# A change to a kernel

A Trainium2 kernel in raw Bass. Each change is traced through the code before it is run; then its result is given, and at the end why.

## The inputs

From the reference program:

~~~python
kernel_name = 'mk_decoder_postln_d1_seqx_r8_7f6edc'
~~~

The reference program's inputs, by name, type and shape:

~~~text
x: float32 [8, 256, 128]
ctx_1024: float32 [8, 512, 128]
L0_attn_W_DKV: float32 [128, 32]
L0_attn_W_UK: float32 [32, 128]
L0_attn_W_UV: float32 [32, 128]
L0_attn_W_UQ: float32 [128, 128]
L0_attn_W_O: float32 [128, 128]
L0_xattn_w_q: float32 [128, 128]
L0_xattn_w_k: float32 [128, 128]
L0_xattn_w_v: float32 [128, 128]
L0_xattn_w_o: float32 [128, 128]
L0_ffn_Wg: float32 [128, 8]
L0_ffn_W1: float32 [8, 128, 256]
L0_ffn_W2: float32 [8, 256, 128]
~~~

## The kernel

This version passes the check below.

~~~python
from contextlib import ExitStack
import concourse.bass as bass
from concourse import mybir
F32 = mybir.dt.float32
F32R = mybir.dt.float32r
BF16 = mybir.dt.bfloat16
ALU = mybir.AluOpType
ACT = mybir.ActivationFunctionType
AX = mybir.AxisListType
P = 128
B, T, D = 8, 256, 128
TC = 512
H, HD = 16, 8
E, HID = 8, 256
QT = T // P
NT = B * QT
SCALE = float(HD) ** -0.5
LN_EPS = 1e-5
TOPW_EPS = 1e-8
GATE = 17
MASKED = -1e30
KV = 512
VW = 32
ROW_M = 4 * HD
class Phase:
    def __init__(self, n, causal, keys, batches_per_step, ahead, item0, unit0, bank0, step0, batch0):
        self.n, self.causal, self.keys = n, causal, keys
        self.KC = keys // P
        self.bps = batches_per_step
        self.ahead = ahead
        self.G = 4 * batches_per_step
        self.S = B // batches_per_step
        self.UH = 2 if causal else 1
        self.UN = 4 // self.UH
        self.MB = 4 if causal else 8
        self.item0, self.unit0, self.bank0, self.step0, self.batch0 = item0, unit0, bank0, step0, batch0
        self.qcols = T * batches_per_step
        self.slots = 4
        self.x0 = self.x1 = 0
    def item(self, i, j):
        return i * self.G + (self.item0 + j)
    def units(self, i, j):
        return i * (self.G * self.UN) + (self.unit0 + j * self.UN)
    def banks(self, i, j):
        return i * (self.G * self.MB) + (self.bank0 + j * self.MB)
    def later(self, i, j, less, main, nxt):
        t = j + self.ahead - less
        if t < self.G:
            return (self, i, t) if main else None
        if nxt is self:
            return self, i, t
        if nxt is not None and j + nxt.ahead - less >= self.G:
            return nxt, 0, j + nxt.ahead - less - self.G
        return None
    def earlier(self, i, j, back, main, prev):
        if j >= back:
            return (self, i, j - back) if main else None
        if prev is self:
            return self, i, j - back
        return (prev, prev.S - 1, j - back + prev.G) if prev else None
    def events(self, i, j, hh, main, nxt, prev):
        ev = []
        if hh == 0:
            t = self.later(i, j, 1, main, nxt)
            if t:
                ev.append(("max_T",) + t)
        if hh == 1:
            t = self.earlier(i, j, 2, main, prev)
            if t:
                ev.append(("U_T",) + t)
        if nxt:
            for name, at in (("K", (0, 1)), ("Q", (0, 3)), ("V", (2, 3))):
                if (j, hh) == at:
                    ev.append((name, nxt) + ((i, 1) if nxt is self else (0, 0)))
        for after, slot, name in ((2, 3, "ctx_T"), (3, 2, "out_proj"), (4, 3, "x_T")):
            t = self.earlier(i, j, after, main, prev)
            if t and hh == slot and t[2] % 4 == 3:
                ev.append((name,) + t)
        return ev
    def count(self, main, nxt, prev):
        return sum(len(self.events(0, j, hh, main, nxt, prev)) for j in range(self.G) for hh in range(4))
    def x_start(self, i):
        if isinstance(i, int) and i == -1:
            return self.x0 - self.count(False, self, None)
        if isinstance(i, int) and i == 0:
            return self.x0
        full = self.count(True, self, self)
        if isinstance(i, int) and i == self.S:
            return self.x1 + full * (self.S - 2) + self.count(True, None, self)
        return i * full + (self.x1 - full)
    def slots_of_step(self, i, main, nxt, prev):
        x, n = self.x_start(i), 0
        for j in range(self.G):
            for hh in range(4):
                evs = []
                for ev in self.events(i, j, hh, main, nxt, prev):
                    evs.append(ev + (x + n,))
                    n += 1
                yield j, hh, evs
def run_steps(eng, first, second, step, peel=1):
    step(first, -1, False, first, None)
    step(first, 0, True, first, None)
    with eng.Fori(1, first.S - 1) as i:
        step(first, i, True, first, first)
    step(first, first.S - 1, True, second, first)
    step(second, 0, True, second, first)
    with eng.Fori(1, second.S - peel) as i:
        step(second, i, True, second, second)
    for i in range(second.S - peel, second.S - 1):
        step(second, i, True, second, second)
    step(second, second.S - 1, True, None, second)
    step(second, second.S, False, None, second)
def run_blocks(eng, block):
    block(0)
    with eng.Fori(1, 4) as tb:
        block(tb)
def wait(eng, sem, value):
    if not isinstance(value, int) or value > 0:
        eng.wait_ge(sem, value)
def decoder_layer(nc, x_tok_d, kvT_d, wdkvT_d, wuk_d, wuv_d, self_wq_d, self_wo_d,
                  cross_wq_d, cross_wk_d, cross_wv_d, cross_wo_d, wg_d, w1_d, w2_d, out_d):
    SELF = Phase(0, True, T, 2, 3, 0, 0, 0, 0, 0)
    items, units, banks = B * 4, B * 4 * SELF.UN, B * 4 * SELF.MB
    CROSS = Phase(1, False, TC, 1, 2, items, units, banks, SELF.S, B)
    SELF.x0 = 1 + SELF.count(False, SELF, None)
    SELF.x1 = SELF.x0 + SELF.count(True, SELF, None)
    CROSS.x0 = SELF.x_start(SELF.S - 1) + SELF.count(True, CROSS, SELF)
    CROSS.x1 = CROSS.x0 + CROSS.count(True, CROSS, SELF)
    XN = CROSS.x_start(CROSS.S) + CROSS.count(False, None, CROSS)
    ALL_UNITS, ALL_BANKS = units + B * 4 * CROSS.UN, banks + B * 4 * CROSS.MB
    ctx = ExitStack()
    with ctx:
        def sb(name, shape, dt=F32):
            return ctx.enter_context(nc.sbuf_tensor(name, shape, dt))
        def pb(name, shape):
            return ctx.enter_context(nc.psum_tensor(name, shape, F32))
        def sem(name):
            return ctx.enter_context(nc.semaphore(name))
        x_tok = sb("x_tok", [P, NT, D])
        xT = sb("xT", [P, B * T])
        kvT = sb("kvT", [P, KV])
        w_self = sb("w_self", [P, 4, D])
        w_cross = sb("w_cross", [P, 4, D])
        w_lat = sb("w_lat", [32, 3, D])
        w_gate = sb("w_gate", [P, E])
        w1 = sb("w1", [P, E, HID])
        w2 = sb("w2", [P, E, 2, D])
        ident = sb("ident", [P, P])
        ident_b = sb("ident_b", [P, P], BF16)
        mask_b = sb("mask_b", [P, P], BF16)
        k_parts = sb("k_parts", [P, 2, KV], F32R)
        q_parts = sb("q_parts", [P, 2, KV], F32R)
        k_stack = sb("k_stack", [P, 8192], F32R)
        q_stack = sb("q_stack", [P, 8192], F32R)
        probs = sb("probs", [P, 2, 4096])
        v_new = sb("v_new", [P, KV // P, D])
        v_aug = sb("v_aug", [P, KV // P, H, VW])
        mx = sb("mx", [P, 2, QT, 4])
        mx_row = sb("mx_row", [4, 2, T], F32R)
        u_sb = sb("u_sb", [P, T])
        rden = sb("rden", [P, QT, 4])
        ctxn = sb("ctxn", [P, QT, D])
        ctxT = sb("ctxT", [P, T])
        y_sb = sb("y_sb", [P, 4, D])
        xn = sb("xn", [P, QT, D])
        stats = sb("stats", [P, 4, 6])
        mv = sb("mv", [P, 4, 2])
        rstd = sb("rstd", [P, 4])
        minus_half = sb("minus_half", [P, 4])
        relu = sb("relu", [P, 2, 2, 512])
        act2 = sb("act2", [P, 2, 2, 512])
        lg_sb = sb("lg_sb", [E, 512])
        lmax = sb("lmax", [P, 4])
        lsub = sb("lsub", [P, 4, E])
        lexp = sb("lexp", [P, 4, E])
        lsum = sb("lsum", [P, 4])
        lrec = sb("lrec", [P, 4])
        gp = sb("gp", [P, 4, 2 * E])
        top = sb("top", [P, 4, E])
        rest = sb("rest", [P, 4, 2 * E])
        comb = sb("comb", [P, 4, E])
        acc = sb("acc", [P, 4, D])
        res = sb("res", [P, 4, D])
        ps_s = pb("ps_s", [P, 2, 1024])
        ps_m = pb("ps_m", [P, 2, 512])
        ps_u = pb("ps_u", [P, 512])
        ps_x = pb("ps_x", [P, 512])
        k_scr = [nc.dram_tensor("k_scr_s", (SELF.S, 4, P, KV), F32).ap(),
                 nc.dram_tensor("k_scr_c", (CROSS.S, 4, P, KV), F32).ap()]
        q_scr = [nc.dram_tensor("q_scr_s", (SELF.S, 4, P, SELF.qcols), F32).ap(),
                 nc.dram_tensor("q_scr_c", (CROSS.S, 4, P, CROSS.qcols), F32).ap()]
        kv_loaded = sem("kv_loaded")
        taken = sem("taken")
        x_loaded = sem("x_loaded")
        lat_loaded = sem("lat_loaded")
        w_loaded = sem("w_loaded")
        ffn_loaded = sem("ffn_loaded")
        init_done = sem("init_done")
        q_stack_zero = sem("q_stack_zero")
        const_done = sem("const_done")
        qk_done = sem("qk_done")
        exp_done = sem("exp_done")
        masked = sem("masked")
        max_done = sem("max_done")
        max_read = sem("max_read")
        q_row_zero = sem("q_row_zero")
        mx_loaded = [sem(f"mx_loaded{p}") for p in range(2)]
        pv_done = sem("pv_done")
        u_read = sem("u_read")
        x_full = sem("x_full")
        x_read = sem("x_read")
        hi_done = sem("hi_done")
        spilled = sem("spilled")
        stack_loaded = [[sem(f"stack{n}_{s}") for s in range(ph.slots)] for n, ph in enumerate((SELF, CROSS))]
        v_spread = sem("v_spread")
        rden_done = sem("rden_done")
        ln_chain = sem("ln_chain")
        mv_ready = sem("mv_ready")
        rstd_chain = sem("rstd_chain")
        x_new = sem("x_new")
        lg_done, lg_read, lt_done, lt_sub, lt_exp = (sem("lg_done"), sem("lg_read"), sem("lt_done"),
                                                     sem("lt_sub"), sem("lt_exp"))
        gate_chain = sem("gate_chain")
        h_done, relu_done, sq_done = sem("h_done"), sem("relu_done"), sem("sq_done")
        y_done, acc_chain = sem("y_done"), sem("acc_chain")
        fin_chain, fin_mv, fin_rstd = sem("fin_chain"), sem("fin_mv"), sem("fin_rstd")
        fin_done = sem("fin_done")
        stored = sem("stored")
        def apart(eng):
            eng.sem_inc(taken, 1)
        W = {SELF: w_self, CROSS: w_cross}
        def k_view(ph, slot_item, hh):
            n = (4 * slot_item + hh) * ph.keys
            return k_stack[:, n:n + ph.keys]
        def q_view(ph, slot_item, hh, q0=0, q1=T):
            n = (4 * slot_item + hh) * T
            return q_stack[:, n + q0:n + q1]
        block = ctx.enter_context(nc.Block())
        @block.sync
        def _(sp):
            sp.dma_start(w_lat[:, 0, :], wdkvT_d).then_inc(lat_loaded, 16)
            sp.dma_start(w_lat[:, 1, :], wuk_d).then_inc(lat_loaded, 16)
            sp.dma_start(w_lat[:, 2, :], wuv_d).then_inc(lat_loaded, 16)
            sp.dma_start(kvT[:, :], kvT_d[0]).then_inc(kv_loaded, 16)
            def step(ph, i, main, nxt, prev):
                for j, hh, evs in ph.slots_of_step(i, main, nxt, prev):
                    for name, eph, ei, arg, x in evs:
                        if name == "max_T":
                            sp.wait_ge(x_read, x + 1)
                            c = (arg % eph.G) * 4 * T
                            sp.dma_start(q_stack[ROW_M:ROW_M + 1, c:c + 4 * T].bitcast(F32),
                                         mx_row[:, arg % 2, :].bitcast(F32)).then_inc(mx_loaded[arg % 2], 16)
                        if name in ("K", "Q"):
                            sp.wait_ge(x_read, x + 1)
                            apart(sp)
                            scr = (k_scr if name == "K" else q_scr)[eph.n][ei + arg]
                            parts, cols = (k_parts, KV) if name == "K" else (q_parts, eph.qcols)
                            order = "(rep hl) p k -> rep p hl k" if name == "K" else "(hl rep) p k -> rep p hl k"
                            dst = scr.rearrange(order, rep=2)
                            for rep in range(2):
                                sp.dma_start(dst[rep], parts[:, :, 0:cols].bitcast(F32)).then_inc(spilled, 16)
                        if name == "V" and not (eph is CROSS and isinstance(ei, int) and ei + arg == CROSS.S - 1):
                            sp.wait_ge(x_full, x + 1)
                            apart(sp)
                            sp.dma_start(kvT[:, :], kvT_d[ei + (arg + eph.step0 + 1)]).then_inc(kv_loaded, 16)
                    per = ph.G // ph.slots
                    if hh == 3 and nxt and j % per == per - 1:
                        slot = j // per
                        if main:
                            sp.wait_ge(qk_done, ph.units(i, j + 1))
                            apart(sp)
                        elif slot == 0:
                            sp.wait_ge(const_done, 1)
                            sp.wait_ge(q_stack_zero, 1)
                        nph, ni = (ph, i + 1) if nxt is ph else (nxt, 0)
                        sp.wait_ge(spilled, (i + (2 + ph.step0)) * (16 * 4))
                        apart(sp)
                        for scr, stack, width in ((k_scr, k_stack, nph.keys), (q_scr, q_stack, T)):
                            if nph is SELF:
                                bb, h0 = slot // 2, (slot % 2) * 8
                                cols = 8 * width
                                src = scr[0][ni].rearrange("r (d h) k -> (r d) h k", d=HD)\
                                    [:, h0:h0 + 8, bb * width:(bb + 1) * width]
                            else:
                                cols = 4 * width
                                src = scr[1][ni, :, 32 * slot:32 * slot + 32, :]\
                                    .rearrange("r (d h) k -> r d (h k)", d=HD)
                            sp.dma_start(stack[0:4 * HD, slot * cols:(slot + 1) * cols].bitcast(F32), src)\
                              .then_inc(stack_loaded[nph.n][slot], 16)
            run_steps(sp, SELF, CROSS, step, 2)
            out_v = out_d.rearrange("(b t p) d -> b p t d", t=4, p=P)
            with sp.Fori(0, 4) as tb:
                sp.wait_ge(fin_done, tb * 4 + 4)
                apart(sp)
                sp.dma_start(out_v[tb], res[:, :, :]).then_inc(stored, 16)
            sp.wait_ge(stored, 16 * 4)
        @block.gpsimd
        def _(pool):
            pool.memset(ident[:, :], 0.0).then_inc(init_done, 1)
            pool.memset(ident_b[:, :], 0.0).then_inc(init_done, 1)
            pool.memset(mask_b[:, :], 0.0).then_inc(init_done, 1)
            pool.memset(k_stack[:, :].bitcast(F32), 0.0).then_inc(init_done, 1)
            pool.memset(v_aug[:, :, :, :].rearrange("p a b c -> p (a b c)"), 0.0).then_inc(init_done, 1)
            pool.wait_ge(init_done, 5)
            for m in (ident, ident_b):
                pool.affine_select(out=m[:, :], in_=m[:, :], compare_op=ALU.not_equal, fill=1.0, base=0,
                                   pattern=[[-1, P]], channel_multiplier=1).then_inc(init_done, 1)
            pool.affine_select(out=mask_b[:, :], in_=mask_b[:, :], compare_op=ALU.is_ge, fill=MASKED, base=0,
                               pattern=[[-1, P]], channel_multiplier=1).then_inc(init_done, 1)
            pool.memset(v_aug[:, :, :, HD:HD + 1].rearrange("p a b c -> p (a b c)"), 1.0).then_inc(init_done, 1)
            pool.memset(gp[:, :, E:2 * E], -1.0).then_inc(init_done, 1)
            pool.memset(minus_half[:, :], -0.5).then_inc(init_done, 1)
            pool.wait_ge(init_done, 11)
            pool.memset(k_stack[ROW_M:ROW_M + 1, :].bitcast(F32), -1.0).then_inc(init_done, 1)
            pool.wait_ge(init_done, 12)
            pool.memset(top[:, :, :], -1.0).then_inc(const_done, 1)
            def normalise(y, out, tiles, chain, base, done):
                apart(pool)
                pool.tensor_scalar(rstd[:, 0:tiles], mv[:, 0:tiles, 1], LN_EPS, 1.0, ALU.add, ALU.mult)\
                    .then_inc(chain, 1)
                pool.wait_ge(chain, base + 1)
                pool.tensor_tensor(rstd[:, 0:tiles], rstd[:, 0:tiles], minus_half[:, 0:tiles], ALU.pow)\
                    .then_inc(chain, 1)
                pool.wait_ge(chain, base + 2)
                apart(pool)
                for t in range(tiles):
                    pool.tensor_scalar(out[:, t, :], y[:, t, :], mv[:, t, 0:1], rstd[:, t:t + 1],
                                       ALU.subtract, ALU.mult).then_inc(done, 1)
            def step(ph, i, main, nxt, prev):
                for j in range(ph.G):
                    w = ph.item(i, j)
                    if j == 0 and main:
                        pool.wait_ge(x_read, ph.x_start(i))
                        wait(pool, pv_done, w)
                        apart(pool)
                        pool.tensor_scalar(v_aug[:, :, :, 0:HD],
                                           v_new[:, :, :].rearrange("p c (h d) -> p c h d", d=HD),
                                           1.0, 0.0, ALU.mult, ALU.add).then_inc(v_spread, 1)
                        pool.wait_ge(v_spread, i + (ph.step0 + 1))
                    if main and ph.causal:
                        pool.wait_ge(exp_done, ph.units(i, j + 1))
                        apart(pool)
                        pr = probs[:, j % 2, 0:2048].rearrange("p (b q) -> p b q", q=256)[:, :, 0:P]
                        pool.affine_select(out=pr, in_=pr, compare_op=ALU.is_ge, fill=0.0, base=0,
                                           pattern=[[0, 8], [1, P]], channel_multiplier=-1)\
                            .then_inc(masked, 1)
                    if main:
                        pool.wait_ge(qk_done, ph.units(i, j + 1))
                        apart(pool)
                        if ph.causal:
                            pool.wait_ge(masked, w + 1)
                            apart(pool)
                        c = j * 4 * T
                        pool.memset(q_stack[ROW_M:ROW_M + 1, c:c + 4 * T].bitcast(F32), 0.0).then_inc(q_row_zero, 1)
                        pool.wait_ge(q_row_zero, w + 1)
                    last = ph.earlier(i, j, 3, main, prev)
                    if last and last[2] % 4 == 3:
                        bph, bi, bj = last
                        bn = bi * bph.bps + (bph.batch0 + bj // 4)
                        pool.wait_ge(mv_ready, bn + 1)
                        normalise(y_sb, xn, QT, rstd_chain, bn * 2, x_new)
                        pool.wait_ge(x_new, bn * QT + QT)
            run_steps(pool, SELF, CROSS, step)
            def block_(tb):
                for e in range(E):
                    n = tb * (2 * E) + 2 * e
                    for c in range(2):
                        pool.wait_ge(relu_done, n + (c + 1))
                        wait(pool, y_done, tb * E + (e - 1))
                        pool.tensor_tensor(act2[:, e % 2, c, :], relu[:, e % 2, c, :], relu[:, e % 2, c, :],
                                           ALU.mult).then_inc(sq_done, 1)
                pool.wait_ge(fin_mv, tb * 4 + 4)
                wait(pool, stored, tb * 16)
                normalise(acc, res, 4, fin_rstd, tb * 2, fin_done)
            run_blocks(pool, block_)
        @block.scalar
        def _(act):
            def copy(out, in_):
                return nc.scalar.activation(out, in_, ACT.Copy)
            act.dma_start(w_self[:, 0, :], self_wq_d).then_inc(w_loaded, 16)
            act.dma_start(w_self[:, 3, :], self_wo_d).then_inc(w_loaded, 16)
            act.dma_start(x_tok[:, :, :], x_tok_d.rearrange("(t p) d -> p t d", p=P)).then_inc(x_loaded, 16)
            for n, d in enumerate((cross_wq_d, cross_wk_d, cross_wv_d, cross_wo_d)):
                act.dma_start(w_cross[:, n, :], d).then_inc(w_loaded, 16)
            act.dma_start(w_gate[:, :], wg_d).then_inc(ffn_loaded, 16)
            act.dma_start(w1[:, :, :], w1_d).then_inc(ffn_loaded, 16)
            act.dma_start(w2[:, :, :, :], w2_d).then_inc(ffn_loaded, 16)
            act.wait_ge(x_full, 1)
            copy(w_self[:, 1:3, :].rearrange("p a b -> p (a b)"), ps_x[:, 0:2 * D]).then_inc(x_read, 1)
            def step(ph, i, main, nxt, prev):
                for j, hh, evs in ph.slots_of_step(i, main, nxt, prev):
                    w = ph.item(i, j)
                    if hh == 0 and ph.earlier(i, j, 2, main, prev):
                        act.wait_ge(pv_done, w - 1)
                        copy(u_sb[:, :], ps_u[:, 0:T]).then_inc(u_read, 1)
                    if main and hh % ph.UH == 0:
                        u = hh // ph.UH
                        act.wait_ge(qk_done, ph.units(i, j) + (u + 1))
                        if hh == 0:
                            wait(act, pv_done, w - 1)
                        if ph.causal:
                            nc.scalar.activation(
                                probs[:, j % 2, u * 1024:u * 1024 + 1024]
                                .rearrange("p (h c) -> p h c", h=2)[:, :, 0:384],
                                ps_s[:, u % 2, :].rearrange("p (h c) -> p h c", h=2)[:, :, 0:384],
                                ACT.Exp, scale=SCALE).then_inc(exp_done, 1)
                        else:
                            nc.scalar.activation(probs[:, j % 2, hh * 1024:hh * 1024 + 1024], ps_s[:, u % 2, :],
                                                 ACT.Exp, scale=SCALE).then_inc(exp_done, 1)
                    for name, eph, ei, arg, x in evs:
                        if name in ("max_T", "K", "Q", "V", "ctx_T", "x_T"):
                            act.wait_ge(x_full, x + 1)
                        if name == "max_T":
                            copy(mx_row[:, arg % 2, :], ps_x[0:4, 0:T]).then_inc(x_read, 1)
                        if name == "K":
                            copy(k_parts[:, 0, :], ps_x[:, 0:KV]).then_inc(hi_done, 1)
                        if name == "Q":
                            copy(q_parts[:, 0, 0:eph.qcols], ps_x[:, 0:eph.qcols]).then_inc(hi_done, 1)
                        if name == "V":
                            wait(act, v_spread, ei + (arg + eph.step0))
                            copy(v_new[:, :, :].rearrange("p c n -> p (c n)"), ps_x[:, 0:KV]).then_inc(x_read, 1)
                        if name == "ctx_T":
                            copy(ctxT[:, :], ps_x[:, 0:T]).then_inc(x_read, 1)
                        if name == "x_T":
                            b = ei * eph.bps + arg // 4
                            copy(x_tok[:, bass.ds(b * QT, QT), :], xn[:, :, :])
                            copy(xT[:, bass.ds(b * T, T)], ps_x[:, 0:T]).then_inc(x_read, 1)
            run_steps(act, SELF, CROSS, step)
            def block_(tb):
                act.wait_ge(lg_done, tb + 1)
                wait(act, lt_done, tb)
                copy(lg_sb[:, :], ps_x[0:E, 0:512]).then_inc(lg_read, 1)
                for e in range(E):
                    if e == 1:
                        act.wait_ge(lt_sub, tb + 1)
                        nc.scalar.activation(lexp[:, :, :], lsub[:, :, :], ACT.Exp).then_inc(lt_exp, 1)
                    for c in range(2):
                        n = tb * (2 * E) + (2 * e + c)
                        act.wait_ge(h_done, n + 1)
                        wait(act, sq_done, n - 3)
                        nc.scalar.activation(relu[:, e % 2, c, :], ps_s[:, e % 2, 512 * c:512 * c + 512],
                                             ACT.Relu).then_inc(relu_done, 1)
            run_blocks(act, block_)
        @block.vector
        def _(dve):
            v = nc.vector
            v.memset(q_stack[:, :].bitcast(F32), 0.0).then_inc(q_stack_zero, 1)
            dve.wait_ge(x_loaded, 16)
            def moments(y, tiles, chain, base, done):
                for t in range(tiles):
                    v.bn_stats(stats[:, t, :], y[:, t, :]).then_inc(chain, 1)
                dve.wait_ge(chain, base + tiles)
                apart(dve)
                for t in range(tiles):
                    done(t, v.bn_aggr(mv[:, t, :], stats[:, t, :]))
            def step(ph, i, main, nxt, prev):
                for j, hh, evs in ph.slots_of_step(i, main, nxt, prev):
                    t_item = ph.later(i, j, 0, main, nxt)
                    if t_item:
                        tph, ti, tj = t_item
                        if tph.causal:
                            dve.wait_ge(max_done, tph.banks(ti, tj) + (hh + 1))
                            v.tensor_reduce(out=mx[:, tj % 2, 0, hh:hh + 1], in_=ps_m[:, hh % 2, 0:P],
                                            axis=AX.X, op=ALU.max)
                            v.tensor_reduce(out=mx[:, tj % 2, 1, hh:hh + 1], in_=ps_m[:, hh % 2, P:3 * P],
                                            axis=AX.X, op=ALU.max).then_inc(max_read, 1)
                        else:
                            for t in range(QT):
                                dve.wait_ge(max_done, tph.banks(ti, tj) + (2 * hh + t + 1))
                                v.tensor_reduce(out=mx[:, tj % 2, t, hh:hh + 1], in_=ps_m[:, t, :],
                                                axis=AX.X, op=ALU.max).then_inc(max_read, 1)
                    for name, eph, ei, arg, x in evs:
                        if name in ("K", "Q"):
                            dve.wait_ge(hi_done, ei * 2 + 2 * (arg + eph.step0) + (2 if name == "Q" else 1))
                            parts, cols = (k_parts, KV) if name == "K" else (q_parts, eph.qcols)
                            v.tensor_tensor(parts[:, 1, 0:cols], ps_x[:, 0:cols],
                                            parts[:, 0, 0:cols].bitcast(F32), ALU.subtract).then_inc(x_read, 1)
                        if name == "U_T":
                            dve.wait_ge(x_full, x + 1)
                            g = arg % 4
                            u = ps_x[:, 0:T].rearrange("p (t h c) -> p t h c", t=QT, c=VW)
                            v.reciprocal(rden[:, :, :], u[:, :, :, HD]).then_inc(rden_done, 1)
                            dve.wait_ge(rden_done, eph.item(ei, arg) + 1)
                            o = ctxn[:, :, 32 * g:32 * g + 32].rearrange("p t (h c) -> p t h c", c=HD)
                            v.tensor_tensor(o, u[:, :, :, 0:HD],
                                            rden[:, :, :, None].broadcast_to([P, QT, 4, HD]),
                                            ALU.mult).then_inc(x_read, 1)
                        if name == "out_proj":
                            dve.wait_ge(x_full, x + 1)
                            b = ei * eph.bps + arg // 4
                            bn = ei * eph.bps + (eph.batch0 + arg // 4)
                            wait(dve, x_new, bn * QT)
                            v.tensor_tensor(y_sb[:, 0:QT, :],
                                            ps_x[:, 0:T].rearrange("p (t d) -> p t d", t=QT),
                                            x_tok[:, bass.ds(b * QT, QT), :], ALU.add).then_inc(x_read, 1)
                            dve.wait_ge(x_read, x + 1)
                            def done(t, ins):
                                if t == QT - 1:
                                    ins.then_inc(mv_ready, 1)
                            moments(y_sb, QT, ln_chain, bn * QT, done)
            run_steps(dve, SELF, CROSS, step)
            def block_(tb):
                g0 = tb * GATE
                def link(ins, n):
                    ins.then_inc(gate_chain, 1)
                    dve.wait_ge(gate_chain, g0 + n)
                    apart(dve)
                def acc_expert(e):
                    dve.wait_ge(y_done, tb * E + (e + 1))
                    for t in range(4):
                        src = x_tok[:, bass.ds(tb * 4 + t, 1), :].rearrange("p a d -> p (a d)") if e == 0 \
                            else acc[:, t, :]
                        v.scalar_tensor_tensor(acc[:, t, :], ps_m[:, e % 2, t * D:(t + 1) * D],
                                               comb[:, t, e:e + 1], src, op0=ALU.mult, op1=ALU.add)\
                            .then_inc(acc_chain, 1)
                dve.wait_ge(lt_done, tb + 1)
                lt = ps_u[:, 0:4 * E].rearrange("p (t e) -> p t e", t=4)
                link(v.tensor_reduce(out=lmax[:, :], in_=lt, axis=AX.X, op=ALU.max), 1)
                v.tensor_tensor(lsub[:, :, :], lt, lmax[:, :, None].broadcast_to([P, 4, E]),
                                ALU.subtract).then_inc(lt_sub, 1)
                dve.wait_ge(lt_exp, tb + 1)
                link(v.tensor_reduce(out=lsum[:, :], in_=lexp[:, :, :], axis=AX.X, op=ALU.add), 2)
                link(v.reciprocal(lrec[:, :], lsum[:, :]), 3)
                link(v.tensor_tensor(gp[:, :, 0:E], lexp[:, :, :], lrec[:, :, None].broadcast_to([P, 4, E]),
                                     ALU.mult), 4)
                for t in range(4):
                    v.max(out=rest[:, t, 0:E], in_=gp[:, t, 0:E]).then_inc(gate_chain, 1)
                dve.wait_ge(gate_chain, g0 + 8)
                link(v.tensor_copy(top[:, :, 0:2], rest[:, :, 0:2]), 9)
                link(v.scalar_tensor_tensor(lsum[:, :], top[:, :, 0], TOPW_EPS, top[:, :, 1],
                                            op0=ALU.add, op1=ALU.add), 10)
                link(v.reciprocal(lrec[:, :], lsum[:, :]), 11)
                for t in range(4):
                    v.match_replace(out=rest[:, t, :], in_to_replace=top[:, t, :], in_values=gp[:, t, :],
                                    imm_value=0.0).then_inc(gate_chain, 1)
                dve.wait_ge(gate_chain, g0 + 15)
                link(v.tensor_tensor(comb[:, :, :], gp[:, :, 0:E], rest[:, :, 0:E], ALU.subtract), 16)
                link(v.tensor_tensor(comb[:, :, :], comb[:, :, :], lrec[:, :, None].broadcast_to([P, 4, E]),
                                     ALU.mult), 17)
                for e in range(E):
                    if e > 0:
                        dve.wait_ge(acc_chain, tb * (4 * E) + 4 * e)
                    else:
                        wait(dve, fin_done, tb * 4)
                    acc_expert(e)
                dve.wait_ge(acc_chain, tb * (4 * E) + 4 * E)
                def done(t, ins):
                    ins.then_inc(fin_mv, 1)
                moments(acc, 4, fin_chain, tb * 4, done)
            run_blocks(dve, block_)
        @block.tensor
        def _(pe):
            mm = nc.tensor.matmul
            pe.wait_ge(lat_loaded, 48)
            for n in range(2):
                last = mm(ps_x[:, n * D:(n + 1) * D], w_lat[:, 0, :], w_lat[:, 1 + n, :], start=True, stop=True)
            last.then_inc(x_full, 1)
            pe.wait_ge(const_done, 1)
            def step(ph, i, main, nxt, prev):
                for j, hh, evs in ph.slots_of_step(i, main, nxt, prev):
                    w = ph.item(i, j)
                    if main and hh % ph.UH == 0:
                        u = hh // ph.UH
                        if hh == 0:
                            pe.wait_ge(mx_loaded[j % 2], i * (8 * ph.G) + 16 * ((ph.item0 + j) // 2 + 1))
                        wait(pe, exp_done, ph.units(i, j) + (u - 1))
                        for h in range(hh, hh + ph.UH):
                            for c in range(ph.KC):
                                q0 = c * P if ph.causal else 0
                                col = (h - hh) * 512 + c * T
                                last = mm(ps_s[:, u % 2, col:col + T - q0],
                                          k_view(ph, j, h)[:, c * P:(c + 1) * P], q_view(ph, j, h, q0, T),
                                          start=True, stop=True)
                        last.then_inc(qk_done, 1)
                    t_item = ph.later(i, j, 0, main, nxt)
                    if t_item:
                        tph, ti, tj = t_item
                        local = tj % tph.G
                        if hh == 0:
                            pe.wait_ge(stack_loaded[tph.n][local // (tph.G // tph.slots)],
                                       ti * 32 + 32 * (tj // tph.G + 1))
                            before = SELF.G if isinstance(ti, int) and ti + tj // tph.G == 0 else tph.G
                            wait(pe, q_row_zero, tph.item(ti, tj) + (1 - before))
                        kv = k_view(tph, local, hh)
                        if tph.causal:
                            wait(pe, max_read, tph.banks(ti, tj) + (hh - 1))
                            m = ps_m[:, hh % 2, 0:512].rearrange("p (b q) -> p b q", q=256)[:, :, 0:P]
                            mm(ps_m[:, hh % 2, 0:P], q_view(tph, local, hh, 0, P), kv[:, 0:P],
                               start=True, stop=False)
                            mm(ps_m[:, hh % 2, P:3 * P], q_view(tph, local, hh, P, T), kv, start=False, stop=False)
                            mm(m, ident_b[:, :], mask_b[:, None, :].broadcast_to([P, 2, P]),
                               start=False, stop=True).then_inc(max_done, 1)
                        else:
                            wait(pe, max_read, tph.banks(ti, tj) + (2 * hh - 1))
                            mm(ps_m[:, 0, :], q_view(tph, local, hh, 0, P), kv,
                               start=True, stop=True).then_inc(max_done, 1)
                    done = ph.earlier(i, j, 1, main, prev)
                    if done:
                        pph, pi, pj = done
                        first = 2 if pph.causal else 0
                        if hh == first:
                            if pph.causal:
                                pe.wait_ge(masked, w)
                            else:
                                pe.wait_ge(exp_done, pph.units(pi, pj + 1))
                            pe.wait_ge(v_spread, pi + (pph.step0 + pj // pph.G + 1))
                            wait(pe, u_read, w - 1)
                        c = hh - first
                        if c >= 0:
                            g, c0 = pj % 4, (pj % pph.G // 4) * pph.KC
                            for h in range(4):
                                q0 = c * P if pph.causal else 0
                                col = h * (512 if pph.causal else 1024) + c * T
                                last = mm(ps_u[32 * h:32 * h + 32, q0:T], v_aug[:, c0 + c, 4 * g + h, :],
                                          probs[:, pj % 2, col:col + T - q0],
                                          start=(c == 0), stop=(c == pph.KC - 1))
                            if hh == 3:
                                last.then_inc(pv_done, 1)
                    if t_item and not tph.causal:
                        wait(pe, max_read, tph.banks(ti, tj) + 2 * hh)
                        mm(ps_m[:, 1, :], q_view(tph, local, hh, P, T), kv,
                           start=True, stop=True).then_inc(max_done, 1)
                    for name, eph, ei, arg, x in evs:
                        wait(pe, x_read, x)
                        if name == "max_T":
                            pe.wait_ge(max_read, eph.banks(ei, arg + 1))
                            for t in range(QT):
                                last = nc.tensor.transpose(ps_x[0:4, t * P:(t + 1) * P], mx[:, arg % 2, t, :],
                                                           ident[:, :])
                        if name == "K":
                            pe.wait_ge(kv_loaded, ei * 16 + 16 * (arg + eph.step0 + 1))
                            last = mm(ps_x[:, 0:KV], W[eph][:, 1, :], kvT[:, :], start=True, stop=True)
                        if name == "Q":
                            if eph is SELF:
                                if isinstance(ei, int) and ei < 0:
                                    pe.wait_ge(w_loaded, 16 * 6)
                                src = kvT[:, :]
                            elif isinstance(ei, int):
                                src = xT[:, (ei + arg) * T:(ei + arg + 1) * T]
                            else:
                                src = xT[:, bass.ds((ei + arg) * T, T)]
                            last = mm(ps_x[:, 0:eph.qcols], W[eph][:, 0, :], src, start=True, stop=True)
                        if name == "V":
                            for c in range(KV // P):
                                last = mm(ps_x[:, c * D:(c + 1) * D], kvT[:, c * P:(c + 1) * P], W[eph][:, 2, :],
                                          start=True, stop=True)
                        if name == "U_T":
                            pe.wait_ge(u_read, eph.item(ei, arg) + 1)
                            for t in range(QT):
                                last = nc.tensor.transpose(ps_x[:, t * P:(t + 1) * P], u_sb[:, t * P:(t + 1) * P],
                                                           ident[:, :])
                        if name == "ctx_T":
                            for t in range(QT):
                                last = nc.tensor.transpose(ps_x[:, t * P:(t + 1) * P], ctxn[:, t, :], ident[:, :])
                        if name == "out_proj":
                            for t in range(QT):
                                last = mm(ps_x[:, t * D:(t + 1) * D], ctxT[:, t * P:(t + 1) * P], W[eph][:, 3, :],
                                          start=True, stop=True)
                        if name == "x_T":
                            pe.wait_ge(x_new, ei * (QT * eph.bps) + QT * (eph.batch0 + arg // 4 + 1))
                            for t in range(QT):
                                last = nc.tensor.transpose(ps_x[:, t * P:(t + 1) * P], xn[:, t, :], ident[:, :])
                        last.then_inc(x_full, 1)
            run_steps(pe, SELF, CROSS, step)
            pe.wait_ge(ffn_loaded, 48)
            pe.wait_ge(x_read, XN)
            pe.wait_ge(exp_done, ALL_UNITS)
            pe.wait_ge(max_read, ALL_BANKS)
            def block_(tb):
                toks = xT[:, bass.ds(tb * 512, 512)]
                def second(e):
                    wait(pe, acc_chain, tb * (4 * E) + 4 * (e - 1))
                    pe.wait_ge(sq_done, tb * (2 * E) + (2 * e + 2))
                    for t in range(4):
                        for c in range(2):
                            last = mm(ps_m[:, e % 2, t * D:(t + 1) * D], act2[:, e % 2, c, t * P:(t + 1) * P],
                                      w2[:, e, c, :], start=(c == 0), stop=(c == 1))
                    last.then_inc(y_done, 1)
                wait(pe, lg_read, tb)
                mm(ps_x[0:E, 0:512], w_gate[:, :], toks, start=True, stop=True).then_inc(lg_done, 1)
                for e in range(E):
                    for c in range(2):
                        wait(pe, relu_done, tb * (2 * E) + (2 * e + c - 3))
                        mm(ps_s[:, e % 2, 512 * c:512 * c + 512], w1[:, e, c * P:(c + 1) * P], toks,
                           start=True, stop=True).then_inc(h_done, 1)
                    if e == 0:
                        pe.wait_ge(lg_read, tb + 1)
                        wait(pe, lt_sub, tb)
                        apart(pe)
                        for t in range(4):
                            last = nc.tensor.transpose(ps_u[:, t * E:(t + 1) * E], lg_sb[:, t * P:(t + 1) * P],
                                                       ident[0:E, 0:E])
                        last.then_inc(lt_done, 1)
                    if e > 0:
                        second(e - 1)
                second(E - 1)
            run_blocks(pe, block_)
def kernel(x, ctx_1024, L0_attn_W_DKV, L0_attn_W_UK, L0_attn_W_UV, L0_attn_W_UQ, L0_attn_W_O,
           L0_xattn_w_q, L0_xattn_w_k, L0_xattn_w_v, L0_xattn_w_o, L0_ffn_Wg, L0_ffn_W1, L0_ffn_W2):
    import numpy as np
    import concourse.bacc as bacc
    from concourse.bass_utils import run_bass_kernel_spmd
    a = {n: np.asarray(v) for n, v in locals().items() if n[0] in "xcL"}
    x, ctx_kv = a["x"], a["ctx_1024"]
    by_dim = np.arange(D).reshape(H, HD).T.reshape(-1)
    by_group = np.arange(D).reshape(4, 4, HD).transpose(0, 2, 1).reshape(-1)
    kvT = np.concatenate([x.reshape(B // 2, KV, D).transpose(0, 2, 1), ctx_kv.transpose(0, 2, 1)])
    arrays = {
        "x_tok": x.reshape(B * T, D),
        "kvT": kvT,
        "wdkvT": a["L0_attn_W_DKV"].T,
        "wuk": a["L0_attn_W_UK"][:, by_dim],
        "wuv": a["L0_attn_W_UV"],
        "self_wq": a["L0_attn_W_UQ"][:, by_dim],
        "self_wo": a["L0_attn_W_O"],
        "cross_wq": a["L0_xattn_w_q"].T[:, by_group],
        "cross_wk": a["L0_xattn_w_k"].T[:, by_group],
        "cross_wv": a["L0_xattn_w_v"].T,
        "cross_wo": a["L0_xattn_w_o"].T,
        "wg": a["L0_ffn_Wg"],
        "w1": a["L0_ffn_W1"].transpose(1, 0, 2),
        "w2": a["L0_ffn_W2"].reshape(E, 2, P, D).transpose(2, 0, 1, 3),
    }
    arrays = {f"{n}_dram": np.ascontiguousarray(v) for n, v in arrays.items()}
    nc = bacc.Bacc("TRN2", target_bir_lowering=False, num_devices=1)
    args = [nc.dram_tensor(n, v.shape, mybir.dt.from_np(v.dtype), kind="ExternalInput").ap()
            for n, v in arrays.items()]
    out = nc.dram_tensor("out_dram", (B * T, D), F32, kind="ExternalOutput").ap()
    decoder_layer(nc, *args, out)
    r = run_bass_kernel_spmd(nc, [arrays], core_ids=[0])
    return r.results[0]["out_dram"].reshape(B, T, D)
~~~

## The check

Each version is built for the chip and then run in the instruction-level simulator with its race detector on. The run must end, and the outputs must be finite and agree with the reference within bounds. A version can fail by a data race, a semaphore race, a deadlock, NaN or inf, wrong values, a read of memory that it has not written, or a refusal by the build. The simulator fills memory that was never written with NaN and refuses most reads of bytes that still belong to an earlier tile.

## Change 1, to the kernel above

~~~diff
--- before.py
+++ after.py
@@ -36,7 +36,10 @@
         self.item0, self.unit0, self.bank0, self.step0, self.batch0 = item0, unit0, bank0, step0, batch0
         self.qcols = T * batches_per_step
         self.slots = 4
-        self.x0 = self.x1 = 0
+        self.at = {"K": (0, 3), "Q": (1, 1), "V": (4, 3)} if causal else {"K": (0, 1), "Q": (3, 1), "V": (2, 3)}
+        self.q_lead = 1 if causal else 2
+        self.load_at = [(2, 3), (3, 3), (5, 3), (7, 3)] if causal else [(1, 1), (2, 1), (3, 1), (3, 3)]
+        self.x_before = {}
     def item(self, i, j):
         return i * self.G + (self.item0 + j)
     def units(self, i, j):
@@ -61,33 +64,36 @@
     def events(self, i, j, hh, main, nxt, prev):
         ev = []
         if hh == 0:
+            t = self.earlier(i, j, 2, main, prev)
+            if t:
+                ev.append(("U_T",) + t)
+        if hh == 1:
             t = self.later(i, j, 1, main, nxt)
             if t:
                 ev.append(("max_T",) + t)
-        if hh == 1:
-            t = self.earlier(i, j, 2, main, prev)
-            if t:
-                ev.append(("U_T",) + t)
-        if nxt:
-            for name, at in (("K", (0, 1)), ("Q", (0, 3)), ("V", (2, 3))):
-                if (j, hh) == at:
-                    ev.append((name, nxt) + ((i, 1) if nxt is self else (0, 0)))
+        if nxt is self:
+            for name in ("K", "Q", "V"):
+                lead = self.q_lead if name == "Q" else 1
+                if (j, hh) == self.at[name] and not (isinstance(i, int) and i + lead >= self.S):
+                    ev.append((name, nxt, i, lead))
+        elif nxt:
+            for name in ("K", "Q", "V"):
+                if (j, hh) == self.at[name]:
+                    ev.append((name, nxt, 0, 0))
+            if (j, hh) == (4, 1):
+                ev.append(("Q", nxt, 0, 1))
         for after, slot, name in ((2, 3, "ctx_T"), (3, 2, "out_proj"), (4, 3, "x_T")):
             t = self.earlier(i, j, after, main, prev)
             if t and hh == slot and t[2] % 4 == 3:
                 ev.append((name,) + t)
         return ev
-    def count(self, main, nxt, prev):
-        return sum(len(self.events(0, j, hh, main, nxt, prev)) for j in range(self.G) for hh in range(4))
+    def count(self, i, main, nxt, prev):
+        return sum(len(self.events(i, j, hh, main, nxt, prev)) for j in range(self.G) for hh in range(4))
     def x_start(self, i):
-        if isinstance(i, int) and i == -1:
-            return self.x0 - self.count(False, self, None)
-        if isinstance(i, int) and i == 0:
-            return self.x0
-        full = self.count(True, self, self)
-        if isinstance(i, int) and i == self.S:
-            return self.x1 + full * (self.S - 2) + self.count(True, None, self)
-        return i * full + (self.x1 - full)
+        if isinstance(i, int):
+            return self.x_before[i]
+        full = self.x_before[2] - self.x_before[1]
+        return i * full + (self.x_before[1] - full)
     def slots_of_step(self, i, main, nxt, prev):
         x, n = self.x_start(i), 0
         for j in range(self.G):
@@ -97,19 +103,25 @@
                     evs.append(ev + (x + n,))
                     n += 1
                 yield j, hh, evs
-def run_steps(eng, first, second, step, peel=1):
+def run_steps(eng, first, second, step):
     step(first, -1, False, first, None)
     step(first, 0, True, first, None)
     with eng.Fori(1, first.S - 1) as i:
         step(first, i, True, first, first)
     step(first, first.S - 1, True, second, first)
     step(second, 0, True, second, first)
-    with eng.Fori(1, second.S - peel) as i:
+    with eng.Fori(1, second.S - 2) as i:
         step(second, i, True, second, second)
-    for i in range(second.S - peel, second.S - 1):
-        step(second, i, True, second, second)
+    step(second, second.S - 2, True, second, second)
     step(second, second.S - 1, True, None, second)
     step(second, second.S, False, None, second)
+def count_events(first, second, x):
+    for ph, other in ((first, None), (second, first)):
+        for i in range(-1 if ph is first else 0, ph.S + (ph is second)):
+            ph.x_before[i] = x
+            nxt = ph if i < ph.S - 1 else second if ph is first else None
+            x += ph.count(i, 0 <= i < ph.S, nxt, None if i < 0 else ph if i > 0 else other)
+    return x
 def run_blocks(eng, block):
     block(0)
     with eng.Fori(1, 4) as tb:
@@ -122,11 +134,7 @@
     SELF = Phase(0, True, T, 2, 3, 0, 0, 0, 0, 0)
     items, units, banks = B * 4, B * 4 * SELF.UN, B * 4 * SELF.MB
     CROSS = Phase(1, False, TC, 1, 2, items, units, banks, SELF.S, B)
-    SELF.x0 = 1 + SELF.count(False, SELF, None)
-    SELF.x1 = SELF.x0 + SELF.count(True, SELF, None)
-    CROSS.x0 = SELF.x_start(SELF.S - 1) + SELF.count(True, CROSS, SELF)
-    CROSS.x1 = CROSS.x0 + CROSS.count(True, CROSS, SELF)
-    XN = CROSS.x_start(CROSS.S) + CROSS.count(False, None, CROSS)
+    XN = count_events(SELF, CROSS, 1)
     ALL_UNITS, ALL_BANKS = units + B * 4 * CROSS.UN, banks + B * 4 * CROSS.MB
     ctx = ExitStack()
     with ctx:
@@ -209,8 +217,8 @@
         u_read = sem("u_read")
         x_full = sem("x_full")
         x_read = sem("x_read")
-        hi_done = sem("hi_done")
-        spilled = sem("spilled")
+        k_hi, q_hi = sem("k_hi"), sem("q_hi")
+        k_spilled, q_spilled = sem("k_spilled"), sem("q_spilled")
         stack_loaded = [[sem(f"stack{n}_{s}") for s in range(ph.slots)] for n, ph in enumerate((SELF, CROSS))]
         v_spread = sem("v_spread")
         rden_done = sem("rden_done")
@@ -258,23 +266,25 @@
                             order = "(rep hl) p k -> rep p hl k" if name == "K" else "(hl rep) p k -> rep p hl k"
                             dst = scr.rearrange(order, rep=2)
                             for rep in range(2):
-                                sp.dma_start(dst[rep], parts[:, :, 0:cols].bitcast(F32)).then_inc(spilled, 16)
+                                sp.dma_start(dst[rep], parts[:, :, 0:cols].bitcast(F32))\
+                                  .then_inc(k_spilled if name == "K" else q_spilled, 16)
                         if name == "V" and not (eph is CROSS and isinstance(ei, int) and ei + arg == CROSS.S - 1):
                             sp.wait_ge(x_full, x + 1)
                             apart(sp)
                             sp.dma_start(kvT[:, :], kvT_d[ei + (arg + eph.step0 + 1)]).then_inc(kv_loaded, 16)
-                    per = ph.G // ph.slots
-                    if hh == 3 and nxt and j % per == per - 1:
-                        slot = j // per
+                    if nxt and (j, hh) in ph.load_at:
+                        slot = ph.load_at.index((j, hh))
+                        nph, ni = (ph, i + 1) if nxt is ph else (nxt, 0)
                         if main:
-                            sp.wait_ge(qk_done, ph.units(i, j + 1))
+                            sp.wait_ge(qk_done, ph.units(i, (slot + 1) * (ph.G // ph.slots)))
                             apart(sp)
                         elif slot == 0:
                             sp.wait_ge(const_done, 1)
                             sp.wait_ge(q_stack_zero, 1)
-                        nph, ni = (ph, i + 1) if nxt is ph else (nxt, 0)
-                        sp.wait_ge(spilled, (i + (2 + ph.step0)) * (16 * 4))
-                        apart(sp)
+                        if slot == 0:
+                            sp.wait_ge(k_spilled, (i + (2 + ph.step0)) * 32)
+                            sp.wait_ge(q_spilled, (i + (2 + ph.step0)) * 32)
+                            apart(sp)
                         for scr, stack, width in ((k_scr, k_stack, nph.keys), (q_scr, q_stack, T)):
                             if nph is SELF:
                                 bb, h0 = slot // 2, (slot % 2) * 8
@@ -287,7 +297,7 @@
                                     .rearrange("r (d h) k -> r d (h k)", d=HD)
                             sp.dma_start(stack[0:4 * HD, slot * cols:(slot + 1) * cols].bitcast(F32), src)\
                               .then_inc(stack_loaded[nph.n][slot], 16)
-            run_steps(sp, SELF, CROSS, step, 2)
+            run_steps(sp, SELF, CROSS, step)
             out_v = out_d.rearrange("(b t p) d -> b p t d", t=4, p=P)
             with sp.Fori(0, 4) as tb:
                 sp.wait_ge(fin_done, tb * 4 + 4)
@@ -413,9 +423,9 @@
                         if name == "max_T":
                             copy(mx_row[:, arg % 2, :], ps_x[0:4, 0:T]).then_inc(x_read, 1)
                         if name == "K":
-                            copy(k_parts[:, 0, :], ps_x[:, 0:KV]).then_inc(hi_done, 1)
+                            copy(k_parts[:, 0, :], ps_x[:, 0:KV]).then_inc(k_hi, 1)
                         if name == "Q":
-                            copy(q_parts[:, 0, 0:eph.qcols], ps_x[:, 0:eph.qcols]).then_inc(hi_done, 1)
+                            copy(q_parts[:, 0, 0:eph.qcols], ps_x[:, 0:eph.qcols]).then_inc(q_hi, 1)
                         if name == "V":
                             wait(act, v_spread, ei + (arg + eph.step0))
                             copy(v_new[:, :, :].rearrange("p c n -> p (c n)"), ps_x[:, 0:KV]).then_inc(x_read, 1)
@@ -471,7 +481,7 @@
                                                 axis=AX.X, op=ALU.max).then_inc(max_read, 1)
                     for name, eph, ei, arg, x in evs:
                         if name in ("K", "Q"):
-                            dve.wait_ge(hi_done, ei * 2 + 2 * (arg + eph.step0) + (2 if name == "Q" else 1))
+                            dve.wait_ge(k_hi if name == "K" else q_hi, ei + (arg + eph.step0 + 1))
                             parts, cols = (k_parts, KV) if name == "K" else (q_parts, eph.qcols)
                             v.tensor_tensor(parts[:, 1, 0:cols], ps_x[:, 0:cols],
                                             parts[:, 0, 0:cols].bitcast(F32), ALU.subtract).then_inc(x_read, 1)
~~~

### Trace

1. The hunks, in diff order.
- `Phase.__init__`: positions `at`, `q_lead`, `load_at`, and the dictionary `x_before`.
- `events`: U_T moves to hh 0 and max_T to hh 1. K, Q and V take per-phase positions. CROSS Q leads by 2 steps, and an extra Q with arg 1 sits at (4,1) of the SELF→CROSS step.
- `count`, `x_start`, `count_events`, XN: numbering of x_full and x_read.
- `run_steps`: second loop is 1..S-3, with step S-2 peeled.
- Semaphores: hi_done becomes k_hi/q_hi, and spilled becomes k_spilled/q_spilled.
- sync: spill increments. Stack loads follow `load_at`, and only slot 0 waits for spills.
- scalar and vector: hi increments and the DVE wait for k_parts/q_parts.

2. Does the event numbering agree with what is emitted? SELF has S=4 and runs -1, 0, loop 1..2, 3. Steps 1 and 2 both have i+1<4, so their counts match and `full = x_before[2] - x_before[1]` holds. CROSS has S=8 and runs 0, loop 1..5, 6, 7, 8. Its Q needs i+2<8, so it is present through 5 and dropped at 6, which is an integer step. `count_events` gives CROSS 0 the other phase as prev, gives 7 no next, and gives 8 main=False. The start value 1 is the latent-weight copy. The numbering agrees.

3. Does moving U_T to hh 0 starve it? ACT at slot j, hh 0 runs `act.wait_ge(pv_done, w - 1)`, copies ps_u and increments u_read, before its exp. Item j-2's PV finished at slot j-1, hh 3. PE reaches U_T after the slot's QK and max matmuls, with `u_read` due. No cycle appears.

4. Does max_T at hh 1 break mx or mx_row? For SELF, slot j transposes item j+2, whose maxima were taken at slot j-1, while DVE fills the other mx half. mx_row's half is reused at slot j+2, hh 1. PE waits for that item's mx_loaded at slot j+2, hh 0, just before the transpose ACT waits on. For CROSS the wait comes at slot j+1. Both buffers are covered.

5. Are stack slots free when loaded? SELF slots 0..3 load at (2,3), (3,3), (5,3), (7,3), after qk_done for items 1, 3, 5, 7. PE first wants slot 0 at (5,0) and slot 1 at (7,0). CROSS loads at (1,1), (2,1), (3,1), (3,3), after items 0..3, and PE wants slot 0 at (2,0). At the transition, k slots stay 2048 columns wide. q slots are 1024 wide and lie in SELF items 0..3, each finished. These loads do not overrun live operands.

6. Do spill thresholds count exactly? At SELF -1 the wait is 32, with one K and one Q spill. At SELF 3 it is 160: K 0..3 plus c0, and Q 0..3 plus c0. The extra Q at (4,1) is issued after this wait at (2,3). At CROSS 0 it is 192: K has c0 and c1, and Q has c0 and c1. CROSS 0 issues Q c2 at (3,1), and CROSS 1 waits 224 at (1,1). At CROSS 5 the wait is 352, with Q c7 still to be issued at (3,1). Slots 1..3 follow slot 0 on the same issuing queue. No other increment can meet these waits.

7. Are Q and K inputs ready? Extra Q c1 reads xT batch 1, finished in SELF's earlier steps. CROSS Q c7 reads batch 7 at step 5; SELF's x_T for it falls at CROSS 0 (3,3). SELF Q at (1,1) reads kvT before V at (4,3), and the kvT reload waits for V's x_full. The DVE q_hi wait for c1 is 0+(1+4+1)=6, and for c2 it is 7; both match ACT's counts.

8. When may q_parts be rewritten? ACT runs `copy(q_parts[:, 0, 0:eph.qcols], ...)` after only `x_full, x + 1`. The old spill must therefore reach ACT through PE. In CROSS step i, Q falls at (3,1). The sync engine waits q_spilled at (1,1), then loads slot 0, and PE waits stack_loaded at (2,0), so the old spill has landed. In SELF the previous Q is a whole step old, with PE's wait at (5,0) between. k_parts is covered by the same waits.

9. Does that chain exist for the two Qs within SELF step 3? Q c0 is at (1,1); its two DMAs read q_parts columns 0:256. Q c1 is at (4,1), and ACT then overwrites q_parts half 0 in those columns, with DVE overwriting half 1. The sync engine waits `q_spilled` 160 at (2,3) and then issues the slot 0 load. The first PE wait for a CROSS load needs t=j+2≥8, which is slot 6. At slot 4, PE handles SELF item 7 and waits stack_loaded[0][3] from the step before. No stack wait carries the completion to (4,1).

10. Could mx_loaded carry it? PE at (4,0) waits for item 4. Its max_T is at slot 2, hh 1, and the sync engine issues that DMA before the q_spilled wait at (2,3). Item 5's DMA, at (3,1), follows the wait, but PE waits for it only at (5,0), past (4,1). DMA (2,1) is issued after the c0 spill on one queue. The Trainium skill's DMA page says completion is not FIFO per issuing engine and that only the full completion count shows a transfer has finished. Its completion therefore does not cover the spill.

11. Any other path out of the sync engine? `kv_loaded` is waited at K (0,3), before Q c0. `taken` has no waiter. x_read, hi, masked, v_spread and qk_done come from compute engines, none of which has waited on q_spilled. The old DMA read and the new ACT and DVE writes of q_parts have no ordering edge. This is a finding, in SBUF.

12. Remaining places: v_new is rewritten after v_spread, and v_aug's spread waits for all of the previous step's x_read. CROSS's last kvT reload is skipped at integer step 6, where ei+arg=7. The new semaphores take no SBUF.

13. Weighing: the counts, slots and event order hold. The fault is the extra Q at SELF step 3 (4,1), which rewrites q_parts while nothing proves Q c0's spill finished. Some three slots of work separate them, so values would probably be right, but a detector that follows semaphores should report the pair. The residual doubt is whether it orders DMAs of one queue. The forecast is a data race on q_parts.

Verdict before the run: it fails with a data race (chance of passing: 24 in 100).

### Result

The version failed with a data race.

~~~text
RaceCondition: Single-core race (core 0)
WRITE(q_parts) without proper synchronization with prior op READ(q_parts) that updates q_spilled to 160, but this WRITE only waited on q_spilled >= 128. The prior op is SDMA packets on HWDGE queue of SP (qSPDynamicHW) engines 0,1,2,3,4,5,6,7,8,9,10,11,12,13,14,15 (#87 on engine 0).
Prior Instruction I-262 :  SP DMACopy out=[dt.float32@q_scr_c_set+32768:[[256, 128], [65536, 2], [1, 256]]] in=[dt.float32@q_parts_set:[[1024, 128], [512, 2], [1, 256]]] queue=qSPDynamicHW mode=Copy oob_is_err=True cce_op=AluOpType.bypass single_packet=False ant_dge_precooked=True  update:S[q_spilled]+=16
Current Instruction I-1619 : ACT Activation wait:S[x_full]>=92 out=[dt.float32r@q_parts_set:[[1024, 128], [1, 256]]] in=[dt.float32@ps_x_set:[[512, 128], [1, 256]], 0, 1, 0] func=ActivationFunctionType.Copy  update:S[q_hi]++1
~~~

## Trying a fix

Step 9 found it: I-262 is the second spill of Q c0, taking `q_spilled` to 160, and I-1619 is ACT's Q c1 copy at (4,1), which is covered only to 128. A wait at that copy also orders DVE through `q_hi`.

~~~diff
--- before.py
+++ after.py
@@ -426,4 +426,5 @@
                             copy(k_parts[:, 0, :], ps_x[:, 0:KV]).then_inc(k_hi, 1)
                         if name == "Q":
+                            wait(act, q_spilled, ei * 32 + 32 * (arg + eph.step0))
                             copy(q_parts[:, 0, 0:eph.qcols], ps_x[:, 0:eph.qcols]).then_inc(q_hi, 1)
                         if name == "V":
~~~

Each Q adds 32, so the wait asks for 0 at the first Q, 128 at c0, 160 at c1 and 192 at c2: exactly the earlier spills. The next increments follow this copy through `q_hi` and `x_read`, so none can race the wait. The sync engine issued the awaited DMAs earlier without needing this copy, so no cycle arises. K keeps its stack-load chain. A later fault hidden by the first remains the main risk. Chance of passing: 88 in 100.

The patched version passed the check.

The run confirms that ACT's wait closes the reported pair, and the check met no later fault; the patched version was not run on a chip. The patch cures the fault. At every other Q the earlier stack-load chain already supplies this order, so the only order the patch adds that was missing is c0's spill before c1's rewrite; ACT's work behind that copy waits with it. The extra Q at (4,1) stays, and K needs no such edit, having one spill pair per step.

## Why change 1 failed

The deciding rule is from the Trainium skill's DMA page: only the full completion count proves a DMA finished. A compute engine that reuses its source must receive that proof, or another that every read of the source is over, directly or through a chain of waits. Before the change, one Q per step left a stack load, issued after the spill wait, and PE's wait for that load between successive rewrites of `q_parts`.

A chip has the same unordered read and overwrite, so a late spill could store c1's values as c0's; about three slots of work separate the two, so it need not show in a given run (not run on a chip).

The trace in hindsight. The forecast was right, and by the reported cause. Step 9 decided it, and steps 10 and 11 rightly closed the other paths. For step 10 there is a second reason: within one ring a later packet's write does follow an earlier packet's read, but c0's spill is spread over 16 engines, and nothing orders engines against each other. The `mx_row` DMA reads only 4 partitions and so, by the rule for choosing engines, runs on at most 4. The result settles step 13's doubt: queue order did not cover this pair. The message names ACT's write of half 0; DVE's write of half 1 is not named, and in the patched version it follows ACT's wait through `q_hi`.

To carry over. Whenever a staging buffer that a DMA reads is refilled, for instance when a moved prefetch puts two fills into one step, trace the proof that the DMA has read it, as a rule its full completion count, to the engine that overwrites the buffer. A wait on the issuing engine helps only once something carries it across.
